# A change to a kernel

A Trainium2 kernel in raw Bass. Each change is traced through the code before it is run; then its result is given, and at the end why.

## The inputs

The reference program's inputs, by name, type and shape:

~~~text
x: float32 [1, 256, 256]
ctx_1024: float32 [1, 4096, 256]
mask_Bx1xS2_bk0: bool [1, 1, 4096]
mask_Bx1xSxS2_bf1: bool [1, 1, 256, 4096]
L0_xattn_W_out: float32 [256, 256]
L0_xattn_scale: float32 []
L0_xattn_log_C: float32 []
L0_attn_w_qkv: float32 [768, 256]
L0_attn_b_qkv: float32 [768]
L0_attn_qn_w: float32 [16]
L0_attn_kn_w: float32 [16]
L0_attn_w_proj: float32 [256, 256]
L0_attn_b_proj: float32 [256]
L0_ffn_weight: float32 [256, 256]
L1_xattn_Wq: float32 [256, 256]
L1_xattn_bq: float32 [256]
L1_xattn_Wk: float32 [256, 256]
L1_xattn_bk: float32 [256]
L1_xattn_Wv: float32 [256, 256]
L1_xattn_bv: float32 [256]
L1_xattn_Wo: float32 [256, 256]
L1_xattn_bo: float32 [256]
L1_attn_Wq: float32 [16, 64, 256]
L1_attn_bq: float32 [16, 64]
L1_attn_Wk: float32 [16, 64, 256]
L1_attn_bk: float32 [16, 64]
L1_attn_Wv: float32 [16, 64, 256]
L1_attn_bv: float32 [16, 64]
L1_attn_proj: float32 [1024, 256]
L1_ffn_g1: float32 [256]
L1_ffn_g2: float32 [256]
L1_ffn_Wq: float32 [256, 256]
L1_ffn_Wkc: float32 [64, 256]
L1_ffn_Wvc: float32 [64, 256]
L1_ffn_Wo: float32 [256, 256]
L1_ffn_Wr: float32 [8, 256]
L1_ffn_expert_bias: float32 [8]
L1_ffn_sW1: float32 [256, 256]
L1_ffn_sW2: float32 [256, 256]
L1_ffn_sW3: float32 [256, 256]
L1_ffn_eW1: float32 [8, 256, 256]
L1_ffn_eW2: float32 [8, 256, 256]
L1_ffn_eW3: float32 [8, 256, 256]
~~~

## The kernel

This version passes the check below. Parts that the changes do not touch are left out, as marked.

~~~python
from contextlib import ExitStack
import numpy as np
import concourse.bass as bass
from concourse import mybir
F32 = mybir.dt.float32
BF16 = mybir.dt.bfloat16
I32 = mybir.dt.int32
U8 = mybir.dt.uint8
ALU = mybir.AluOpType
ACT = mybir.ActivationFunctionType
AX = mybir.AxisListType
P = 128
S = 256
D = 256
S2 = 4096
H = 16
DH = D // H
QT = S // P
KT = D // P
NCH = S2 // P
UNIT_CH = NCH // 2
UNIT_KEYS = UNIT_CH * P
GROUP_CH = 4
GROUPS = UNIT_CH // GROUP_CH
PARTS = 3
MAXROW = 96
# ... lines 27 to 32 stand in the diff
N_EXP = 8
F_H = 4
ROUND = 12582912.0
RSQRT_MAGIC = float(0x5F3759DF)
class Kern:
    def __init__(self, nc, ctx, ins, out):
        self.nc, self.ctx, self.i, self.out = nc, ctx, ins, out
        self.sems = {}
        self.dve_ordered = [0]
# ... lines 42 to 46 left out
    def sem(self, name):
        if name not in self.sems:
            self.sems[name] = self.ctx.enter_context(self.nc.semaphore(name))
        return self.sems[name]
class Order:
    def __init__(self, eng, sem, count):
        self.eng, self.sem, self.count = eng, sem, count
    def link(self, ins):
        self.count[0] += 1
        ins.then_inc(self.sem, 1)
        self.eng.wait_ge(self.sem, self.count[0])
        return self.count[0]
def allocate(k):
    nc = k.nc
    k.kd0 = nc.dram_tensor("k_parts_l0", [H, PARTS * DH, S2], BF16, kind="Internal").ap()
    k.kd1 = nc.dram_tensor("k_parts_l1", [H, PARTS * DH, S2], BF16, kind="Internal").ap()
    k.qd = nc.dram_tensor("q_parts", [2, H, PARTS * DH, S], BF16, kind="Internal").ap()
    k.ps = k.ctx.enter_context(nc.psum_tensor("ps", [P, 8, 512], F32))
    k.x = k.sb("x", [P, QT, D])
# ... lines 66 to 74 left out
    k.xn = k.sb("xn", [P, QT, D])
    k.xnT = k.sb("xnT", [P, KT, S])
    k.o_nat = k.sb("o_nat", [P, QT, D])
# ... lines 78 to 80 left out
    k.q_p = k.sb("q_p", [P, PARTS, KT, S], BF16)
    k.q_all = k.sb("q_all", [P, H, S], BF16)
    k.q_st = k.sb("q_st", [P, 2, S], BF16)
    k.k_st = k.sb("k_st", [P, 4, UNIT_KEYS], BF16)
    k.v_st = k.sb("v_st", [P, 2, NCH, 32])
    k.v_rows = k.sb("v_rows", [P, NCH, D])
    k.v_proj = k.sb("v_proj", [P, NCH, D])
# ... lines 88 to 90 left out
    k.keep = k.sb("keep", [P, NCH])
    k.keep_u8 = k.sb("keep_u8", [P, NCH], U8)
# ... lines 93 to 96 left out
    k.bkv1 = k.sb("bkv1", [1, 2, D])
    k.w1_q = k.sb("w1_q", [P, KT, D])
    k.w1_o = k.sb("w1_o", [P, KT, D])
    k.b1_qo = k.sb("b1_qo", [1, 2, D])
# ... lines 101 to 104 left out
    k.m_blk = k.sb("m_blk", [P, QT, S2 // 512])
    k.m_neg = k.sb("m_neg", [P, QT])
    k.m_res = k.sb("m_res", [P, 2, QT])
    k.m_parts = k.sb("m_parts", [P, QT, PARTS], BF16)
    k.q_m = k.sb("q_m", [P, 2, S], BF16)
    vf = k.v_rows[:, :, :].rearrange("p c d -> p (c d)")
# ... lines 111 to 113 left out
    k.bias_rows = k.sb("bias_rows", [1, 4 * D])
# ... lines 115 to 118 left out
    k.w_out0, k.wk1, k.wv1, k.w_ffn0 = [carve(KT * D).rearrange("p (t n) -> p t n", t=KT) for _ in range(4)]
    k.w_qkv0 = carve(KT * 3 * D).rearrange("p (t n) -> p t n", t=KT)
    k.w_proj0 = carve(H // 4 * D).rearrange("p (t n) -> p t n", t=H // 4)
    k.ctx_blk = carve(KT * CBLK).rearrange("p (t n) -> p t n", t=KT)
    k.kd_r = carve(2 * CBLK).rearrange("p (t n) -> p t n", t=2)
    k.kd_bf = carve(PARTS * CBLK).bitcast(BF16).rearrange("p (b s n) -> p b s n", b=2, s=PARTS)
    k.b_qkv0, k.b_proj0 = k.bias_rows[:, 0:3 * D], k.bias_rows[:, 3 * D:4 * D]
# ... lines 126 to 143 left out
    k.w_qkn = k.sb("w_qkn", [P, 2, DH])
    k.nmax = k.sb("nmax", [P, 2 * H])
    k.sums = k.sb("sums", [P, 2 * H])
    k.inv = k.sb("inv", [P, 2 * H])
    k.w_tern = k.sb("w_tern", [P, KT, D], BF16)
# ... lines 149 to 153 left out
    k.a_q = k.sb("a_q", [P, QT, D], BF16)
# ... lines 155 to 157 left out
    k.q_mask = pf[:, 0:H * S].rearrange("p (h q) -> p h q", q=S)
# ... lines 159 to 161 left out
    k.v_self = pf[:, 6656:7680].rearrange("p (t h n) -> p t h n", t=KT, h=H)
# ... lines 163 to 184 left out
    vp = k.v_proj[:, :, :].rearrange("p c d -> p (c d)")
# ... lines 186 to 188 left out
def layer_norm(k, dve, link, src, dst, done):
# ... lines 190 to 195 left out
    for t in range(QT):
        v.tensor_scalar(dst[:, t, :], src[:, t, :], k.ln_mv[:, t, 0:1], k.rs_y[:, t:t + 1],
                        ALU.subtract, ALU.mult).then_inc(done, 1)
# ... lines 199 to 204 left out
        link(vec.scalar_tensor_tensor(out=t, in0=t, scalar=-0.5, in1=v, op0=ALU.mult, op1=ALU.mult))
        link(vec.scalar_tensor_tensor(out=y, in0=t, scalar=1.5, in1=y, op0=ALU.add, op1=ALU.mult))
# ... lines 207 to 212 left out
def split_q(k, link):
    v = k.nc.vector
    link(v.tensor_copy(k.q_p[:, 0], k.q_f[:, :, :]))
    link(v.tensor_tensor(k.q_r[:, :, :], k.q_f[:, :, :], k.q_p[:, 0], ALU.subtract))
    link(v.tensor_copy(k.q_p[:, 1], k.q_r[:, :, :]))
    return v.tensor_tensor(k.q_p[:, 2], k.q_r[:, :, :], k.q_p[:, 1], ALU.subtract)
def store_q_parts(k, sp, layer):
    split, stored, loaded = k.sem("q_split"), k.sem("q_stored"), k.sem("q_loaded")
    sp.wait_ge(split, layer + 1)
    for p in range(PARTS):
# ... lines 223 to 225 left out
    sp.wait_ge(stored, 16 * PARTS * KT * (layer + 1))
    rows = [(r * DH, r // 2) for r in range(2 * PARTS)] + [(LOROW, 0)]
    for row, p in rows:
        sp.dma_start(k.q_all[row:row + DH, :, :],
                     k.qd[layer, :, p * DH:(p + 1) * DH, :].rearrange("h d q -> d h q")).then_inc(loaded, 16)
    sp.wait_ge(loaded, 16 * len(rows) * (layer + 1))
def load_k_unit(k, sp, kd, h, half, slot, loaded):
    ks = slice(half * UNIT_KEYS, (half + 1) * UNIT_KEYS)
    for r in range(PARTS):
# ... lines 235 to 257 stand in the diff
            link = Order(pool, k.sem("pool_order"), k.pool_ordered).link
            link(g.memset(k.ident[:, :], 0.0))
            link(g.affine_select(out=k.ident[:, :], in_=k.ident[:, :], compare_op=ALU.not_equal, fill=1.0, base=0,
                                 pattern=[[-1, P]], channel_multiplier=1))
            link(g.memset(k.w_proj0[:, :, :], 0.0))
            link(g.memset(k.ones_row[:, :], 1.0))
            link(g.memset(k.ones_sq[:, :], 1.0))
# ... lines 265 to 278 stand in the diff
            one = k.sem("small_in")
# ... lines 280 to 320 stand in the diff
            link = Order(dve, k.sem("dve_order"), k.dve_ordered).link
            dve.wait_ge(k.sem("x_in"), 16)
            layer_norm(k, dve, link, k.x, k.xn, k.sem("xn0"))
            dve.wait_ge(k.sem("pool_order"), 2)
            link(v.tensor_copy(k.ident_bf[:, :], k.ident[:, :]))
            link(v.tensor_reduce(k.quad_sum[:, :], k.ident[:, :].rearrange("p (g j) -> p j g", g=4), AX.X, ALU.add))
            link(v.tensor_reduce(k.head_mask[:, :], k.ident[:, :].rearrange("p (j d) -> p j d", d=DH), AX.X, ALU.add))
            dve.wait_ge(k.sem("small_in"), 48)
            link(v.tensor_scalar(k.keep[:, :], k.keep_u8[:, :], -1.0, 1.0, ALU.mult, ALU.add))
            dve.wait_ge(k.sem("pool_order"), 6)
            for b in range(2):
                link(v.tensor_copy(k.v_st[:, b, :, DH], k.keep[:, :]))
            dve.wait_ge(k.sem("xnT_ps"), 1)
# ... lines 334 to 348 stand in the diff
            pe.wait_ge(k.sem("xn0"), QT)
            transpose_rows(k, k.xn, 0, k.sem("xnT_ps"))
def stage_cross0(k):
    nc, i = k.nc, k.i
    probs = k.probs[:, :, :, :]
    s = {n: k.sem("a_" + n) for n in (
        "scores", "tanh", "exp", "pv", "staged", "acc_copied", "sel", "o_read", "rec", "blk_in",
# ... lines 356 to 361 stand in the diff
        @block.sync
        def _(sp):
            ctx_blocks = i["ctxT"].rearrange("(t p) n -> p t n", p=P)
            def body(it, more):
                for j in range(4):
                    if more:
                        sp.wait_ge(s["scores"], it * 16 + 4 * (j + 1))
                        load_k_unit(k, sp, k.kd0, 2 * it + 2 + j // 2, j % 2, j, k_in[j])
                    if j < 2:
                        sp.wait_ge(s["kd_split"], 2 * it + j + 1)
                        for p in (1, 2, 0):
                            sp.dma_start(k.kd1[8 * j:8 * j + 8, p * DH:(p + 1) * DH, bass.ds(sp.snap(it * CBLK), CBLK)],
                                         k.kd_bf[:, j, p, :]).then_inc(kd_out[j], 16)
                if more:
# ... lines 376 to 389 stand in the diff
            def stage(h, b, fresh):
                if not fresh:
                    pool.wait_ge(s["pv"], 2 * h - 2)
# ... lines 393 to 400 stand in the diff
        @block.scalar
        def _(act):
            a = nc.scalar
            def body(it, first):
                for j in range(4):
                    u = 4 * it + j
                    for g in range(GROUPS):
                        act.wait_ge(s["scores"], 4 * u + g + 1)
                        if g == 0 and not (first and j < 2):
                            act.wait_ge(s["pv"], u - 1)
                        a.activation(probs[:, j % 2, 4 * g:4 * g + 4, :], scores_bank(g), ACT.Tanh).then_inc(s["tanh"], 1)
                    act.wait_ge(s["tanh"], 4 * u + 4)
                    a.activation(probs[:, j % 2], probs[:, j % 2], ACT.Exp, bias=k.neg_cap[:, 0:1], scale=k.cap[:, 0:1]
                                 ).then_inc(s["exp"], 1)
            body(0, True)
            with act.Fori(1, H // 2) as it:
                body(it, False)
        @block.tensor
        def _(pe):
            t = nc.tensor
            def qk(it, j, g, first):
# ... lines 422 to 433 left out
                last.then_inc(s["scores"], 1)
# ... lines 435 to 452 left out
            def project(it, j, first):
# ... lines 454 to 465 left out
                else:
                    for m in range(2):
                        ch = 2 * (j - 2) + m
                        o = k.ps[:, bank, m * D:(m + 1) * D]
# ... lines 470 to 473 left out
            def body(it, first):
                for j in range(4):
                    pit, pj = (it - 1, 3) if j == 0 else (it, j - 1)
                    for g, cs in enumerate([[], [0, 1], [2], [3]]):
                        qk(it, j, g, first)
                        for c in cs:
                            if not (first and j == 0):
                                pv(pit, pj, c, first)
                    if j == 1 and not first:
                        sel(2 * it - 1, 1)
# ... lines 484 to 489 stand in the diff
            for c in range(4):
                pv(H // 2 - 1, 3, c, False)
            sel(H - 1, 1)
        @block.vector
        def _(dve):
            v = nc.vector
            def split_k(it, j, first):
# ... lines 497 to 500 left out
                if not first:
                    dve.wait_ge(kd_out[j], 16 * PARTS * it)
                v.tensor_copy(k.kd_bf[:, j, 0, :], src).then_inc(s["kd_ops"], 1)
                dve.wait_ge(s["kd_ops"], base + 1)
                v.tensor_tensor(k.kd_r[:, j, :], src, k.kd_bf[:, j, 0, :], ALU.subtract).then_inc(s["kd_ops"], 1)
# ... lines 506 to 508 left out
                v.tensor_tensor(k.kd_bf[:, j, 2, :], k.kd_r[:, j, :], k.kd_bf[:, j, 1, :], ALU.subtract).then_inc(s["kd_split"], 1)
            def body(it, first):
                for j in range(4):
                    if j % 2 == 0 and not (first and j == 0):
                        copy_acc(2 * it - 1 + j // 2, (j // 2 + 1) % 2)
                    if j == 1 and not first:
                        normalise(2 * it - 1, 1)
                    if j == 3:
                        normalise(2 * it, 0)
                    if j < 2:
                        split_k(it, j, first)
                    else:
                        dve.wait_ge(s["proj"], 4 * it + j + 1)
                        v.tensor_copy(k.v_proj[:, bass.ds(4 * it + 2 * (j - 2), 2), :],
                                      k.ps[:, 6 + j % 2, :].rearrange("p (c d) -> p c d", d=D)).then_inc(s["v_copied"], 1)
            def copy_acc(h, b):
                dve.wait_ge(s["pv"], 2 * h + 2)
                v.tensor_copy(k.acc_sb[:, b, :], k.ps[:, 4 + b, 0:S]).then_inc(s["acc_copied"], 1)
            def normalise(h, b):
                o = k.ps[:, 4 + b, S:S + 32 * QT].rearrange("p (q n) -> p q n", q=QT)
                dve.wait_ge(s["sel"], h + 1)
                v.reciprocal(k.rec[:, b, :], o[:, :, DH]).then_inc(s["rec"], 1)
# ... lines 531 to 537 stand in the diff
            normalise(H - 1, 1)
def rows_linear(k, src, n_k, w, bias, bank, done):
    t = k.nc.tensor
    for q in range(QT):
        o = k.ps[:, bank, q * D:(q + 1) * D]
        for c in range(n_k):
            last = t.matmul(o, src[:, c, q * P:(q + 1) * P], w[:, c, :], start=(c == 0),
                            stop=(bias is None and c == n_k - 1))
# ... lines 546 to 548 left out
def update_pe(k, pe, tag, src, n_k, w, bias, turn, norm=True):
    if turn:
# ... lines 551 to 556 left out
def update_dve(k, dve, link, tag, turn, norm=True):
    v = k.nc.vector
    if turn:
# ... lines 560 to 568 left out
class Small:
    def __init__(self, k, heads, step, causal, q_of, k_of, v_of, out_of, interleave=1):
# ... lines 571 to 575 left out
        self.pairs = [(h0 + r, q) for h0 in range(0, heads, 2 * step) for r in range(step) for q in range(QT)]
        k.small_pairs += len(self.pairs)
    def tiles(self, q):
        return q + 1 if self.causal else QT
def small_pe(k, pe, a):
    t = k.nc.tensor
    s = {n: k.sem("small_" + n) for n in ("S", "exp", "pn", "PT", "PT_copied", "out")}
    def scores(n):
        h0, q = a.pairs[n]
        nk = a.tiles(q) * P
        if n >= 2:
            pe.wait_ge(s["exp"], 2 * (a.base + n - 1))
        for e in range(2):
            o = k.ps[:, n % 2, e * S:e * S + nk]
            last = t.matmul(o, a.q_of(h0 + e * a.step, q), a.k_of(h0 + e * a.step, nk), start=True, stop=not a.causal)
            if a.causal:
                last = t.matmul(o[:, nk - P:nk], k.ident_bf[:, :], k.causal[:, :], start=False, stop=True)
        last.then_inc(s["S"], 1)
    def turn(n):
        h0, q = a.pairs[n]
        pe.wait_ge(s["pn"], 2 * (a.base + n + 1))
        if n >= 2:
            pe.wait_ge(s["PT_copied"], a.base + n - 1)
        for e in range(2):
            for c in range(a.tiles(q)):
                last = t.transpose(k.ps[:, 2 + n % 2, (2 * e + c) * P:(2 * e + c + 1) * P],
                                   k.sp_rows[:, n % 2, e, c * P:(c + 1) * P], k.ident[:, :])
        last.then_inc(s["PT"], 1)
    def values(n):
        h0, q = a.pairs[n]
        pe.wait_ge(s["PT_copied"], a.base + n + 1)
        for e in range(2):
            for r in range(a.interleave):
                for c in range(a.tiles(q)):
                    cols = k.sp_T[:, n % 2, (2 * e + c) * P:(2 * e + c + 1) * P].rearrange("p (m r) -> p m r", r=a.interleave)
                    last = t.matmul(a.out_of(h0 + e * a.step, q, r), a.v_of(h0 + e * a.step, c), cols[:, :, r],
                                    start=(c == 0), stop=(c == a.tiles(q) - 1))
# ... lines 613 to 624 stand in the diff
    s = {n: k.sem("small_" + n) for n in ("max", "exp", "PT", "PT_copied", "out")}
    def copy_turned(n):
        q = a.pairs[n][1]
        nk = a.tiles(q) * P
        act.wait_ge(s["PT"], a.base + n + 1)
        if n >= 2:
            act.wait_ge(s["out"], a.base + n - 1)
        sc.activation(k.sp_T[:, n % 2, :].rearrange("p (e m) -> p e m", e=2)[:, :, 0:nk],
                      k.ps[:, 2 + n % 2, :].rearrange("p (e m) -> p e m", e=2)[:, :, 0:nk], ACT.Copy).then_inc(s["PT_copied"], 1)
    for n, (h0, q) in enumerate(a.pairs):
# ... lines 635 to 644 left out
    copy_turned(len(a.pairs) - 1)
def small_dve(k, dve, a):
    v = k.nc.vector
    s = {n: k.sem("small_" + n) for n in ("S", "max", "exp", "pn", "inv")}
    def row_max(n):
        q = a.pairs[n][1]
        nk = a.tiles(q) * P
        dve.wait_ge(s["S"], a.base + n + 1)
# ... lines 653 to 668 stand in the diff
    att = Small(k, H, 1, False,
                q_of=lambda h, q: k.q_mask[:, h, q * P:(q + 1) * P],
                k_of=lambda h, nk: k.kT_self[:, h // 8, 0:nk],
                v_of=lambda h, c: k.v_self[:, c, h, :],
                out_of=lambda h, q, r: k.ps[32 * (h % 4):32 * (h % 4) + 32, 4 + h // 8, (h // 4 % 2) * S + q * P:(h // 4 % 2) * S + (q + 1) * P])
    with nc.Block() as block:
        @block.gpsimd
# ... lines 676 to 678 left out
        def _(pe):
            update_pe(k, pe, "a", k.oT, KT, k.w_out0, None, True)
            pe.wait_ge(k.sem("a_xnT"), 1)
            for q in range(QT):
                for c in range(KT):
                    t.matmul(k.ps[:, 3 + q, :], k.xnT[:, c, q * P:(q + 1) * P], k.w_qkv0[:, c, 0:2 * D], start=(c == 0), stop=False)
                last = t.matmul(k.ps[:, 3 + q, :], k.ones_row[0:1, 0:P], k.b_qkv0[0:1, 0:2 * D], start=False, stop=True)
            last.then_inc(k.sem("b_qk"), 1)
            rows_linear(k, k.xnT, KT, k.w_qkv0[:, :, 2 * D:3 * D], k.b_qkv0[0:1, 2 * D:3 * D], 5, k.sem("b_v"))
# ... lines 688 to 690 left out
            for q in range(QT):
                for half in range(2):
                    for c in range(KT):
                        last = t.transpose(k.ps[:, half, c * S + q * P:c * S + (q + 1) * P],
                                           k.qk[:, q, half * D + c * P:half * D + (c + 1) * P], k.ident[:, :])
            last.then_inc(k.sem("b_qkT"), 1)
            pe.wait_ge(k.sem("b_kT"), 1)
            pe.wait_ge(k.sem("b_qm_dve"), H // 2)
            pe.wait_ge(k.sem("b_qm_act"), H // 2)
            pe.wait_ge(k.sem("b_v_in"), 1)
            small_pe(k, pe, att)
            update_pe(k, pe, "b", k.oT_pad, 4, k.w_proj0, k.b_proj0[0:1, :], False, norm=False)
# ... lines 703 to 713 left out
        def _(act):
# ... lines 715 to 717 left out
            for h in range(8, H):
                sc.activation(k.q_mask[:, h, :], k.ps[:, 0, S:2 * S], ACT.Copy, scale=k.head_mask[:, h - 8:h - 7]).then_inc(k.sem("b_qm_act"), 1)
            small_act(k, act, att)
        @block.vector
        def _(dve):
            link = Order(dve, k.sem("dve_order"), k.dve_ordered).link
            update_dve(k, dve, link, "a", True)
            vec.tensor_reduce(k.w_sum[:, :], k.w_ffn0[:, :, :].rearrange("p t n -> p (t n)"), AX.X, ALU.add,
# ... lines 726 to 735 left out
            link(vec.tensor_scalar(k.w_qkn[:, 0, :], k.w_qkn[:, 0, :], 1.0 / np.sqrt(DH), None, ALU.mult))
            heads = k.qk[:, :, :].rearrange("p t (h d) -> p (t h) d", d=DH)
            link(vec.tensor_tensor(heads, heads, k.rs_y[:, :].unsqueeze(2).to_broadcast([P, 4 * H, DH]), ALU.mult))
            for q in range(QT):
                row = k.qk[:, q, :].rearrange("p (s h d) -> p s h d", s=2, d=DH)
                vec.tensor_tensor(row, row, k.w_qkn[:, :, :].unsqueeze(2).to_broadcast([P, 2, H, DH]), ALU.mult).then_inc(k.sem("b_qkn"), 1)
            dve.wait_ge(k.sem("b_qkT"), 1)
            vec.tensor_copy(k.kT_self[:, :, :].rearrange("p t n -> p (t n)"), k.ps[:, 1, :]).then_inc(k.sem("b_kT"), 1)
            dve.wait_ge(k.sem("b_qm_act"), H // 2)
# ... lines 745 to 747 left out
            link(vec.tensor_scalar(k.w_scale[:, :], k.ps[:, 7, 0:1], 1.0 / (D * D), 1e-8, ALU.mult, ALU.add))
            link(vec.reciprocal(k.w_inv[:, :], k.w_scale[:, :]))
            link(vec.tensor_scalar(k.w_ffn0[:, :, :], k.w_ffn0[:, :, :], k.w_inv[:, 0:1], ROUND, ALU.mult, ALU.add))
            link(vec.tensor_scalar(k.w_ffn0[:, :, :], k.w_ffn0[:, :, :], -ROUND, 1.0, ALU.add, ALU.min))
            link(vec.tensor_scalar(k.w_tern[:, :, :], k.w_ffn0[:, :, :], -1.0, None, ALU.max))
            small_dve(k, dve, att)
            dve.wait_ge(k.sem("small_out"), att.base + len(att.pairs))
# ... lines 755 to 769 left out
            for q in range(QT):
                link(vec.scalar_tensor_tensor(out=k.x[:, q, :], in0=k.ps[:, 3, q * D:(q + 1) * D], scalar=k.a_scale[:, q:q + 1],
# ... lines 772 to 776 left out
def stage_cross1_prepare(k):
    nc = k.nc
    with nc.Block() as block:
# ... lines 780 to 784 left out
        def _(pool):
            g = nc.gpsimd
            link = Order(pool, k.sem("pool_order"), k.pool_ordered).link
# ... lines 788 to 791 left out
        def _(act):
            act.wait_ge(k.sem("d_mask_in"), 16)
            for q in range(QT):
                nc.scalar.activation(k.mask_bias[:, q, :], k.mask_u8[:, q, :], ACT.Copy, scale=-MASKED, bias=MASKED,
                                     accum_out=k.mask_sum[:, q:q + 1]).then_inc(k.sem("d_bias"), 1)
        @block.vector
        def _(dve):
            v = nc.vector
            link = Order(dve, k.sem("dve_order"), k.dve_ordered).link
            dve.wait_ge(k.sem("d_bias"), QT)
            link(v.tensor_scalar(k.any_keep[:, :], k.mask_sum[:, :], MASKED * (S2 - 0.5), 1.0 / np.sqrt(DH), ALU.is_gt, ALU.mult))
# ... lines 803 to 806 left out
            for q in range(QT):
                v.tensor_scalar(k.xn[:, q, :], k.ps[:, 3, q * D:(q + 1) * D], k.any_keep[:, q:q + 1], None, ALU.mult).then_inc(k.sem("d_q_rows"), 1)
# ... lines 809 to 812 left out
        def _(pe):
            rows_linear(k, k.xnT, KT, k.w1_q, k.b1_qo[0:1, 0, :], 3, k.sem("d_q"))
# ... lines 815 to 818 left out
def stage_cross1(k):
    nc = k.nc
    groups = 2 * GROUPS
    m_blocks = S2 // 512
# ... lines 823 to 829 left out
    s = {n: k.sem("d_" + n) for n in (
        "scores", "exp", "pv", "q_staged", "v_staged", "m_scores", "m_read", "m_ops", "m_parts",
# ... lines 832 to 836 left out
    def pairs_of_heads(eng, body):
        body(0, True, False)
        with eng.Fori(1, H // 2 - 1) as it:
            body(it, False, False)
        body(H // 2 - 1, False, True)
    with nc.Block() as block:
        @block.sync
        def _(sp):
# ... lines 845 to 851 left out
            with sp.Fori(1, H // 2) as it:
                for b in range(2):
                    sp.wait_ge(s["m_read"], n_m * 2 * it + n_m * (b - 1))
                    load_q(2 * it + b, b)
                    for j in (2 * b, 2 * b + 1):
                        sp.wait_ge(s["scores"], 16 * it - 16 + 4 * (j + 1))
                        load_k_unit(k, sp, k.kd1, 2 * it + b, j % 2, j, k_in[j])
        @block.gpsimd
        def _(pool):
            g = nc.gpsimd
            def stage(h, b, fresh):
                if not fresh:
                    pool.wait_ge(s["scores"], groups * h - groups)
# ... lines 865 to 867 left out
                g.tensor_copy(k.v_st[:, b, :, 0:DH], k.v_proj[:, :, bass.ds(h * DH, DH)]).then_inc(s["v_staged"], 1)
            stage(0, 0, True)
            stage(1, 1, True)
            with pool.Fori(1, H // 2) as it:
# ... lines 872 to 874 left out
        def _(act):
            def body(it, first, last):
                for b in range(2):
                    for g in range(groups):
                        n = 16 * it + 8 * b + g
                        act.wait_ge(s["scores"], n + 1)
                        if not (first and b == 0):
                            act.wait_ge(s["pv"], n - groups + 1)
                        nc.scalar.activation(probs[:, g], scores_bank(g), ACT.Exp).then_inc(s["exp"], 1)
                        if g == 1 and not (first and b == 0):
                            copy_acc(2 * it + b - 1, 1 - b)
                    if not (last and b == 1):
                        m_rows(2 * it + b + 1, 1 - b)
            def m_rows(h, b):
                act.wait_ge(s["m_turned"], h + 1)
                act.wait_ge(s["q_staged"], h + 1)
                nc.scalar.activation(k.q_st[MAXROW:LOROW, b, :].rearrange("p (t n) -> p t n", t=QT),
                                     k.ps[MAXROW:LOROW, 4:4 + QT, MT0:MT0 + P], ACT.Copy).then_inc(s["m_rows"], 1)
            def copy_acc(h, b):
                act.wait_ge(s["pv"], groups * h + groups)
                nc.scalar.activation(k.acc_sb[:, b, :], k.ps[:, 4 + b, 0:S], ACT.Copy).then_inc(s["acc_copied"], 1)
            m_rows(0, 0)
            pairs_of_heads(act, body)
            copy_acc(H - 1, 1)
        @block.tensor
        def _(pe):
            t = nc.tensor
            def m_scores(it, b, idx, masked, first):
                h = 2 * it + b
                blk, q = divmod(idx, QT)
                half = blk // (m_blocks // 2)
                if idx == 0:
                    pe.wait_ge(qm_in[b], 16 * (it + 1))
                if idx % (n_m // 2) == 0:
                    pe.wait_ge(k_in[2 * b + half], 16 * K_LOADS * (it + 1))
# ... lines 910 to 912 left out
                key0 = (blk % (m_blocks // 2)) * 512
                last = t.matmul(o, k.q_m[0:MAXROW, b, q * P:(q + 1) * P], k.k_st[0:MAXROW, 2 * b + half, key0:key0 + 512],
                                start=True, stop=not masked)
                if masked:
                    last = t.matmul(o, k.ident_bf[:, :], k.mask_bias[:, q, blk * 512:(blk + 1) * 512], start=False, stop=True)
# ... lines 918 to 924 left out
            def qk(it, b, g, masked, first):
# ... lines 926 to 943 left out
                last.then_inc(s["scores"], 1)
# ... lines 945 to 961 left out
            def all_heads(masked):
# ... lines 963 to 967 left out
                def body(it, first, last):
                    for b in range(2):
                        nit, nb = (it, 1) if b == 0 else (it + 1, 0)
                        more = not (last and b == 1)
                        for g in range(groups):
                            m_now = [M_EARLY + sum(m_beside[:g]) + n for n in range(m_beside[g])] if more else []
                            qk(it, b, g, masked, first)
                            for idx in m_now[:1]:
                                m_scores(nit, nb, idx, masked, False)
                            if g >= PV_LAG:
                                pv(it, b, g - PV_LAG, first)
                            for idx in m_now[1:]:
                                m_scores(nit, nb, idx, masked, False)
                            if g == 2 and not (first and b == 0):
                                sel(2 * it + b - 1, 1 - b)
                        for g in range(groups - PV_LAG, groups):
                            pv(it, b, g, first)
                        if not last:
                            for idx in range(M_EARLY):
                                m_scores(it + 1, b, idx, masked, False)
                        if more:
                            m_turn(nit, nb)
                pairs_of_heads(pe, body)
                sel(H - 1, 1)
# ... lines 992 to 997 left out
        def _(dve):
            v = nc.vector
            def m_read(h, idx):
                blk, q = divmod(idx, QT)
                dve.wait_ge(s["m_scores"], n_m * h + idx + 1)
                v.tensor_reduce(k.m_blk[:, q, blk:blk + 1], k.ps[:, 6 + idx % 2, :], AX.X, ALU.max).then_inc(s["m_read"], 1)
            def m_parts(h):
# ... lines 1005 to 1010 left out
                v.tensor_tensor(k.m_res[:, 0, :], k.m_neg[:, :], k.m_parts[:, :, 0], ALU.subtract).then_inc(s["m_ops"], 1)
# ... lines 1012 to 1014 left out
                v.tensor_tensor(k.m_parts[:, :, 2], k.m_res[:, 0, :], k.m_parts[:, :, 1], ALU.subtract).then_inc(s["m_parts"], 1)
            def normalise(h, b):
# ... lines 1017 to 1020 left out
                v.tensor_tensor(k.o_nat[:, :, bass.ds(h * DH, DH)], o[:, :, 0:DH],
                                k.rec[:, b, :].unsqueeze(2).to_broadcast([P, QT, DH]), ALU.mult).then_inc(s["o_read"], 1)
# ... lines 1023 to 1025 left out
            def body(it, first, last):
                for b in range(2):
                    h = 2 * it + b
                    if not (last and b == 1):
                        for idx in range(M_EARLY + sum(m_beside[0:4])):
                            m_read(h + 1, idx)
                    if not (first and b == 0):
                        normalise(h - 1, 1 - b)
                    if not (last and b == 1):
                        for idx in range(M_EARLY + sum(m_beside[0:4]), n_m):
                            m_read(h + 1, idx)
                        m_parts(h + 1)
            pairs_of_heads(dve, body)
            normalise(H - 1, 1)
def load_late_weights(k, sp):
# ... lines 1041 to 1051 left out
    for half in range(2):
        sp.dma_start(k.f_wkc[:, :, half * E_DH:(half + 1) * E_DH],
# ... lines 1054 to 1058 left out
    sp.dma_start(k.f_be, i["L1_ffn_expert_bias"].unsqueeze(0)).then_inc(done, 16)
# ... lines 1060 to 1065 left out
    link(v.scalar_tensor_tensor(out=k.rs_v[:, 0:QT], in0=k.rs_t[:, 0:QT], scalar=1e-6, in1=k.ln_mv[:, :, 1],
                                op0=ALU.add, op1=ALU.add))
# ... lines 1068 to 1075 left out
def stage_self1(k):
# ... lines 1077 to 1099 left out
    with nc.Block() as block:
# ... lines 1101 to 1112 left out
        def _(pool):
            g = nc.gpsimd
            link = Order(pool, k.sem("pool_order"), k.pool_ordered).link
# ... lines 1116 to 1123 left out
        def _(pe):
            update_pe(k, pe, "d", k.oT, KT, k.w1_o, k.b1_qo[0:1, 1, :], True)
            pe.wait_ge(k.sem("d_xnT"), 1)
            pe.wait_ge(k.sem("e_w_in"), 16 * 7)
            for n, (w, m) in enumerate(jobs):
                if n >= 4:
                    wait_evacuated(pe, n)
                if w < 2:
                    for half in range(2):
                        tile = 2 * m + half
                        for c in range(KT):
                            last = t.matmul(k.ps[:, 4 + n % 4, half * S:(half + 1) * S], k.e_w[:, w, c, tile * P:(tile + 1) * P],
                                            k.xnT[:, c, :], start=(c == 0), stop=(c == KT - 1))
                else:
                    cols = slice((m % 2) * 512, (m % 2 + 1) * 512)
                    for c in range(KT):
                        t.matmul(k.ps[:, 4 + n % 4, :], k.xnT[:, c, (m // 2) * P:(m // 2 + 1) * P], k.e_w[:, w, c, cols],
                                 start=(c == 0), stop=False)
                    last = t.matmul(k.ps[:, 4 + n % 4, :], k.ones_row[0:1, 0:P], k.e_bv[0:1, cols], start=False, stop=True)
# ... lines 1143 to 1145 left out
            pe.wait_ge(k.sem("pool_order"), k.pool_ordered[0] - 3)
            small_pe(k, pe, causal)
            pe.wait_ge(k.sem("e_oT"), 1)
            for q in range(QT):
                for c in range(E_T):
                    last = t.matmul(k.ps[:, 1, q * D:(q + 1) * D], k.e_oT[:, q * 8:(q + 1) * 8, :, c], k.e_proj[:, c, :],
# ... lines 1152 to 1203 left out
        def _(act):
            for n in by_act:
                w, m = jobs[n]
                act.wait_ge(k.sem("e_job"), n + 1)
                if w == 1:
                    for half in range(2):
                        ins = sc.activation(k.e_kT[:, 2 * m + half, :], k.ps[:, 4 + n % 4, half * S:(half + 1) * S], ACT.Identity,
                                            bias=k.e_bqk[:, 1, 2 * m + half:2 * m + half + 1])
                else:
                    ins = sc.activation(k.e_v[:, m // 2, (m % 2) * 512:(m % 2 + 1) * 512], k.ps[:, 4 + n % 4, :], ACT.Copy,
# ... lines 1214 to 1217 left out
            sc.activation(k.f_kT, k.ps[:, 5, 0:S], ACT.Copy).then_inc(k.sem("f_qkv"), 1)
            sc.activation(k.f_v, k.ps[:, 6, 0:2 * E_DH].rearrange("p (t n) -> p t n", t=KT), ACT.Copy).then_inc(k.sem("f_qkv"), 1)
# ... lines 1220 to 1233 left out
        def _(dve):
            link = Order(dve, k.sem("dve_order"), k.dve_ordered).link
            update_dve(k, dve, link, "d", True)
            dve.wait_ge(k.sem("e_w_in"), 16 * 7)
            for n in by_dve:
                w, m = jobs[n]
                dve.wait_ge(k.sem("e_job"), n + 1)
                if w == 0:
                    for half in range(2):
                        ins = v.tensor_scalar(k.e_qT[:, 2 * m + half, :], k.ps[:, 4 + n % 4, half * S:(half + 1) * S],
                                              k.e_bqk[:, 0, 2 * m + half:2 * m + half + 1], 1.0 / np.sqrt(E_DH), ALU.add, ALU.mult)
# ... lines 1245 to 1249 left out
            dve.wait_ge(k.sem("small_out"), causal.base + len(causal.pairs))
# ... lines 1251 to 1262 left out
            dve.wait_ge(k.sem("small_out"), latent.base + len(latent.pairs))
# ... lines 1264 to 1273 left out
            of_row = lambda a: a.unsqueeze(2).to_broadcast([P, QT, N_EXP])
            v.tensor_tensor(k.f_lg[:, :, :], k.f_lg[:, :, :], of_row(k.f_w[:, 3, :]), ALU.subtract).then_inc(k.sem("g_lg"), 1)
# ... lines 1276 to 1279 left out
            for q in range(QT):
                others = k.f_rw[:, q, :].unsqueeze(1).to_broadcast([P, N_EXP, N_EXP])
                own = k.f_rw[:, q, :].unsqueeze(2).to_broadcast([P, N_EXP, N_EXP])
                link(v.tensor_tensor(k.f_gt[:, q], others, own, ALU.is_gt))
                link(v.tensor_tensor(k.f_eq[:, q], others, own, ALU.is_equal))
            dve.wait_ge(k.sem("pool_order"), k.pool_ordered[0])
            link(v.tensor_tensor(k.f_eq[:, :, :, :], k.f_eq[:, :, :, :], k.f_low[:, :, :].unsqueeze(1).to_broadcast([P, QT, N_EXP, N_EXP]), ALU.mult))
# ... lines 1287 to 1292 left out
            v.tensor_tensor(k.f_w[:, 0, :], k.f_p[:, 1, :], k.f_p[:, 0, :], ALU.subtract).then_inc(k.sem("g_diff"), 1)
# ... lines 1294 to 1310 left out
            for n in range(N_EXP + 1):
# ... lines 1312 to 1316 left out
                for q in range(QT):
                    v.scalar_tensor_tensor(out=k.x[:, q, :], in0=k.ps[:, 4 + n % 2, q * D:(q + 1) * D],
# ... lines 1319 to 1332 left out
def lay_out(inputs):
    a = {n: np.asarray(v) for n, v in inputs.items()}
    out = {n: a[n] for n in ("x", "ctx_1024", "L1_xattn_bk", "L1_xattn_bv")}
    out["L0_xattn_scale"] = a["L0_xattn_scale"].reshape(1, 1)
    out["L0_xattn_log_C"] = a["L0_xattn_log_C"].reshape(1, 1)
    out["mask_bk0_by_chunk"] = a["mask_Bx1xS2_bk0"].reshape(NCH, P).T
    out["ctxT"] = _t(a["ctx_1024"][0])
    for n in ("L0_attn_b_qkv", "L0_attn_b_proj", "L0_attn_qn_w", "L0_attn_kn_w", "L1_xattn_bq", "L1_xattn_bo",
              "mask_Bx1xSxS2_bf1"):
        out[n] = a[n]
    for n, c in (("bq", "cols"), ("bk", "cols"), ("bv", "row")):
        b = a["L1_attn_" + n].reshape(-1)
        out[f"L1_attn_{n}_{c}"] = b.reshape(E_T, P).T if c == "cols" else b[None]
    for n in ("Wq", "Wk", "Wv"):
        out[f"L1_attn_{n}T"] = _t(a["L1_attn_" + n].reshape(2 * E_T * E_DH, D))
# ... lines 1348 to 1356 left out
def kernel(**inputs):
# ... lines 1358 to 1365 left out
    out = nc.dram_tensor("out", (1, S, D), F32, kind="ExternalOutput").ap()
# ... lines 1367 to 1369 left out
~~~

## The check

Each version is built for the chip and then run in the instruction-level simulator with its race detector on. The run must end, and the outputs must be finite and agree with the reference within bounds. A version can fail by a data race, a semaphore race, a deadlock, NaN or inf, wrong values, a read of memory that it has not written, or a refusal by the build. The simulator fills memory that was never written with NaN and refuses most reads of bytes that still belong to an earlier tile. The race detector takes semaphore waits and drains, with what follows from them, as order. Queue order serves between TensorE's matmuls and transposes, except in the row-tile case below; on another engine it does not order a compute instruction's write after an earlier compute instruction's read, whatever the distance. It also counts as data races, when nothing orders them, two engines on one PSUM bank and 32-partition quadrant, reads included; two matmuls from different row tiles of one tiling mode into one bank and quadrant; and two Pool instructions in which different Q7 cores both read or both write the same 16 partitions, the cores being counted from each operand's start partition. A wait on an engine's compute instruction covers its earlier compute instructions. Most reads of SBUF or PSUM bytes last written under another tensor's name are refused, padding included.

## Change 1, to the kernel above

~~~diff
--- before.py
+++ after.py
@@ -27,6 +27,7 @@
 LOROW = MAXROW + PARTS
 STACK = LOROW + DH
 KSPLIT = 1024
+SPLITS = S2 // KSPLIT
 CBLK = 512
 E_T = 8
 E_DH = 64
@@ -235,23 +236,49 @@
         sp.dma_start(k.k_st[2 * DH * r:2 * DH * (r + 1), slot, :], kd[h, 0:2 * DH, ks]).then_inc(loaded, 16)
     sp.dma_start(k.k_st[LOROW:STACK, slot, :], kd[h, 2 * DH:3 * DH, ks]).then_inc(loaded, 16)
 K_LOADS = PARTS + 1
+def store_k_parts(k, sp, n, parts):
+    t, b = divmod(n, SPLITS)
+    sp.wait_ge(k.sem("k0_split"), n + 1)
+    for p in range(PARTS):
+        sp.dma_start(k.kd0[t * 8:(t + 1) * 8, p * DH:(p + 1) * DH, b * KSPLIT:(b + 1) * KSPLIT],
+                     parts[:, p, :]).then_inc(k.sem(f"k0_stored{n % 2}"), 16)
+def load_ctx_rows(k, eng, half):
+    cols = slice(half * D // 2, (half + 1) * D // 2)
+    eng.dma_start(k.v_rows[:, :, cols], k.i["ctx_1024"].rearrange("a (c p) d -> p (a c) d", p=P)[:, :, cols]
+                  ).then_inc(k.sem(f"ctx_in{half}"), 16)
+def load_early_weights(k, sp):
+    i, w2 = k.i, k.sem("w2_in")
+    sp.dma_start(k.w_out0[:, :, :], i["L0_xattn_W_outT"].rearrange("(t p) n -> p t n", p=P)).then_inc(w2, 16)
+    sp.dma_start(k.w_qkv0[:, :, :], i["L0_attn_w_qkvT"].rearrange("(t p) n -> p t n", p=P)).then_inc(w2, 16)
+    sp.dma_start(k.b_qkv0[:, :], i["L0_attn_b_qkv"].unsqueeze(0)).then_inc(w2, 16)
+    sp.dma_start(k.b_proj0[:, :], i["L0_attn_b_proj"].unsqueeze(0)).then_inc(w2, 16)
+    sp.dma_start(k.w_qkn[:, 0, :], i["L0_attn_qn_w"].unsqueeze(0).to_broadcast([P, DH])).then_inc(w2, 16)
+    sp.dma_start(k.w_qkn[:, 1, :], i["L0_attn_kn_w"].unsqueeze(0).to_broadcast([P, DH])).then_inc(w2, 16)
+    sp.dma_start(k.w_ffn0[:, :, :], i["L0_ffn_weightT"].rearrange("(t p) n -> p t n", p=P)).then_inc(w2, 16)
+    sp.dma_start(k.w1_q[:, :, :], i["L1_xattn_WqT"].rearrange("(t p) n -> p t n", p=P)).then_inc(w2, 16)
+    sp.dma_start(k.w1_o[:, :, :], i["L1_xattn_WoT"].rearrange("(t p) n -> p t n", p=P)).then_inc(w2, 16)
+    sp.dma_start(k.b1_qo[0:1, 0, :], i["L1_xattn_bq"].unsqueeze(0)).then_inc(w2, 16)
+    sp.dma_start(k.b1_qo[0:1, 1, :], i["L1_xattn_bo"].unsqueeze(0)).then_inc(w2, 16)
+    for m in range(4):
+        sp.dma_start(k.w_proj0[32 * m:32 * m + DH, :, :],
+                     i["L0_attn_w_projT"].rearrange("(g m d) n -> m d g n", m=4, d=DH)[m]).then_inc(w2, 16)
 def stage_prepare(k):
     nc, i = k.nc, k.i
-    n_blk = S2 // KSPLIT
+    n_blk = SPLITS
     blk = k.probs[:, 0].rearrange("p c q -> p (c q)").rearrange("p (b n) -> p b n", n=KSPLIT)
     res = k.probs[:, 1].rearrange("p c q -> p (c q)")[:, 0:2 * KSPLIT].rearrange("p (b n) -> p b n", n=KSPLIT)
-    parts = k.v_proj[:, 0:12].rearrange("p c q -> p (c q)").bitcast(BF16).rearrange("p (b s n) -> p b s n", b=2, s=PARTS)
+    parts = k.v_proj[:, 0:24].rearrange("p c q -> p (c q)").bitcast(BF16).rearrange("p (b s n) -> p b s n", b=SPLITS, s=PARTS)
     with nc.Block() as block:
         @block.sync
         def _(sp):
             sp.dma_start(k.x[:, :, :], i["x"].rearrange("a (t p) d -> p (a t) d", p=P)).then_inc(k.sem("x_in"), 16)
-            for n in range(KT * n_blk):
-                t, b = divmod(n, n_blk)
-                if n >= 4:
-                    sp.wait_ge(k.sem("k0_split"), n - 3)
-                sp.dma_start(blk[:, n % 4], i["ctxT"][t * P:(t + 1) * P, b * KSPLIT:(b + 1) * KSPLIT]
-                             ).then_inc(k.sem(f"ctxT_in{n % 4}"), 16)
+            for n in range(n_blk):
+                sp.dma_start(blk[:, n], i["ctxT"][0:P, n * KSPLIT:(n + 1) * KSPLIT]).then_inc(k.sem(f"ctxT_in{n}"), 16)
             store_q_parts(k, sp, 0)
+            for n in range(n_blk):
+                store_k_parts(k, sp, n, parts[:, n])
+            for b in range(2):
+                sp.wait_ge(k.sem(f"k0_stored{b}"), 16 * PARTS * n_blk // 2)
         @block.gpsimd
         def _(pool):
             g = nc.gpsimd
@@ -265,14 +292,6 @@
             link(g.memset(k.v_st[:, :, :, :], 0.0))
             link(g.memset(k.k_st[MAXROW:LOROW, :, :], 1.0))
             link(g.memset(k.q_all[MAXROW:LOROW, :, :], 0.0))
-            for n in range(KT * n_blk):
-                t, b = divmod(n, n_blk)
-                pool.wait_ge(k.sem("k0_split"), n + 1)
-                for p in range(PARTS):
-                    g.dma_start(k.kd0[t * 8:(t + 1) * 8, p * DH:(p + 1) * DH, b * KSPLIT:(b + 1) * KSPLIT],
-                                parts[:, n % 2, p, :]).then_inc(k.sem(f"k0_stored{n % 2}"), 16)
-            for b in range(2):
-                pool.wait_ge(k.sem(f"k0_stored{b}"), 16 * PARTS * KT * n_blk // 2)
         @block.scalar
         def _(act):
             a = nc.scalar
@@ -280,41 +299,22 @@
             act.dma_start(k.l0_scale[:, :], i["L0_xattn_scale"].to_broadcast([P, 1])).then_inc(one, 16)
             act.dma_start(k.l0_logc[:, :], i["L0_xattn_log_C"].to_broadcast([P, 1])).then_inc(one, 16)
             act.dma_start(k.keep_u8[:, :], i["mask_bk0_by_chunk"]).then_inc(one, 16)
-            act.dma_start(k.v_rows[:, :, :], i["ctx_1024"].rearrange("a (c p) d -> p (a c) d", p=P)).then_inc(k.sem("ctx_in"), 16)
-            act.dma_start(k.w_out0[:, :, :], i["L0_xattn_W_outT"].rearrange("(t p) n -> p t n", p=P)).then_inc(k.sem("w1_in"), 16)
+            load_ctx_rows(k, act, 0)
             act.dma_start(k.wk1[:, :, :], i["L1_xattn_WkT"].rearrange("(t p) n -> p t n", p=P)).then_inc(k.sem("w1_in"), 16)
             act.dma_start(k.wv1[:, :, :], i["L1_xattn_WvT"].rearrange("(t p) n -> p t n", p=P)).then_inc(k.sem("w1_in"), 16)
             act.dma_start(k.bkv1[0:1, 0, :], i["L1_xattn_bk"].unsqueeze(0)).then_inc(k.sem("w1_in"), 16)
             act.dma_start(k.bkv1[0:1, 1, :], i["L1_xattn_bv"].unsqueeze(0)).then_inc(k.sem("w1_in"), 16)
-            w2 = k.sem("w2_in")
-            act.dma_start(k.w_qkv0[:, :, :], i["L0_attn_w_qkvT"].rearrange("(t p) n -> p t n", p=P)).then_inc(w2, 16)
-            act.dma_start(k.b_qkv0[:, :], i["L0_attn_b_qkv"].unsqueeze(0)).then_inc(w2, 16)
-            act.dma_start(k.b_proj0[:, :], i["L0_attn_b_proj"].unsqueeze(0)).then_inc(w2, 16)
-            act.dma_start(k.w_qkn[:, 0, :], i["L0_attn_qn_w"].unsqueeze(0).to_broadcast([P, DH])).then_inc(w2, 16)
-            act.dma_start(k.w_qkn[:, 1, :], i["L0_attn_kn_w"].unsqueeze(0).to_broadcast([P, DH])).then_inc(w2, 16)
-            act.dma_start(k.w_ffn0[:, :, :], i["L0_ffn_weightT"].rearrange("(t p) n -> p t n", p=P)).then_inc(w2, 16)
-            act.dma_start(k.w1_q[:, :, :], i["L1_xattn_WqT"].rearrange("(t p) n -> p t n", p=P)).then_inc(w2, 16)
-            act.dma_start(k.w1_o[:, :, :], i["L1_xattn_WoT"].rearrange("(t p) n -> p t n", p=P)).then_inc(w2, 16)
-            act.dma_start(k.b1_qo[0:1, 0, :], i["L1_xattn_bq"].unsqueeze(0)).then_inc(w2, 16)
-            act.dma_start(k.b1_qo[0:1, 1, :], i["L1_xattn_bo"].unsqueeze(0)).then_inc(w2, 16)
-            act.wait_ge(k.sem("pool_order"), 3)
-            for m in range(4):
-                act.dma_start(k.w_proj0[32 * m:32 * m + DH, :, :],
-                              i["L0_attn_w_projT"].rearrange("(g m d) n -> m d g n", m=4, d=DH)[m]).then_inc(w2, 16)
             act.wait_ge(one, 48)
             a.activation(k.cap[:, :], k.l0_logc[:, :], ACT.Exp).then_inc(k.sem("cap"), 1)
             act.wait_ge(k.sem("cap"), 1)
             a.activation(k.neg_cap[:, :], k.cap[:, :], ACT.Copy, scale=-1.0).then_inc(k.sem("cap"), 1)
-            for n in range(KT * n_blk):
-                act.wait_ge(k.sem(f"ctxT_in{n % 4}"), 16 * (n // 4 + 1))
-                if n >= 2:
-                    act.wait_ge(k.sem(f"k0_stored{n % 2}"), 16 * PARTS * (n // 2))
-                a.activation(parts[:, n % 2, 0, :], blk[:, n % 4], ACT.Copy).then_inc(k.sem("k0_hi"), 1)
-                act.wait_ge(k.sem("k0_res"), n + 1)
-                a.activation(parts[:, n % 2, 1, :], res[:, n % 2], ACT.Copy).then_inc(k.sem("k0_mid"), 1)
-            act.wait_ge(k.sem("w1_in"), 80)
-            act.wait_ge(k.sem("w2_in"), 16 * 14)
-            act.wait_ge(k.sem("ctx_in"), 16)
+            for n in range(n_blk + 1):
+                if n < n_blk:
+                    act.wait_ge(k.sem(f"ctxT_in{n}"), 16)
+                    a.activation(parts[:, n, 0, :], blk[:, n], ACT.Copy).then_inc(k.sem("k0_hi"), 1)
+                if n >= 1:
+                    act.wait_ge(k.sem("k0_res"), n)
+                    a.activation(parts[:, n - 1, 1, :], res[:, (n - 1) % 2], ACT.Copy).then_inc(k.sem("k0_mid"), 1)
         @block.vector
         def _(dve):
             v = nc.vector
@@ -334,15 +334,17 @@
             link(v.tensor_scalar(k.q_f[:, :, :].rearrange("p c q -> p (c q)"), k.ps[:, 0, :], k.l0_scale[:, 0:1],
                                  1.0 / np.sqrt(DH), ALU.mult, ALU.mult))
             split_q(k, link).then_inc(k.sem("q_split"), 1)
-            for n in range(KT * n_blk):
-                dve.wait_ge(k.sem("k0_hi"), n + 1)
-                if n >= 2:
-                    dve.wait_ge(k.sem("k0_split"), n - 1)
-                v.tensor_tensor(res[:, n % 2], blk[:, n % 4], parts[:, n % 2, 0, :], ALU.subtract
-                                ).then_inc(k.sem("k0_res"), 1)
-                dve.wait_ge(k.sem("k0_mid"), n + 1)
-                v.tensor_tensor(parts[:, n % 2, 2, :], res[:, n % 2], parts[:, n % 2, 1, :], ALU.subtract
-                                ).then_inc(k.sem("k0_split"), 1)
+            for n in range(n_blk + 1):
+                if n < n_blk:
+                    dve.wait_ge(k.sem("k0_hi"), n + 1)
+                    if n >= 2:
+                        dve.wait_ge(k.sem("k0_split"), n - 1)
+                    v.tensor_tensor(res[:, n % 2], blk[:, n], parts[:, n, 0, :], ALU.subtract
+                                    ).then_inc(k.sem("k0_res"), 1)
+                if n >= 1:
+                    dve.wait_ge(k.sem("k0_mid"), n)
+                    v.tensor_tensor(parts[:, n - 1, 2, :], res[:, (n - 1) % 2], parts[:, n - 1, 1, :], ALU.subtract
+                                    ).then_inc(k.sem("k0_split"), 1)
         @block.tensor
         def _(pe):
             pe.wait_ge(k.sem("pool_order"), 2)
@@ -356,6 +358,9 @@
         "proj", "v_copied", "kd_ops", "kd_split")}
     k_in = [k.sem(f"a_k_in{j}") for j in range(4)]
     kd_out = [k.sem(f"a_kd_out{j}") for j in range(2)]
+    late = k.v_proj[:, 8:NCH].rearrange("p c q -> p (c q)")
+    late_parts = late[:, 0:PARTS * KSPLIT].bitcast(BF16).rearrange("p (b s n) -> p b s n", b=2, s=PARTS)
+    late_blk = late[:, PARTS * KSPLIT:2 * PARTS * KSPLIT].rearrange("p (b n) -> p b n", n=KSPLIT)
     def scores_bank(g):
         return k.ps[:, 2 * (g % 2):2 * (g % 2) + 2, :].rearrange("p b (c q) -> p (b c) q", q=S)
     with nc.Block() as block:
@@ -376,14 +381,29 @@
                     sp.wait_ge(s["proj"], 4 * it + 4)
                     sp.dma_start(k.ctx_blk[:, :, :], ctx_blocks[:, :, bass.ds(sp.snap(it * CBLK + CBLK), CBLK)]
                                  ).then_inc(s["blk_in"], 16)
+            def load_split(n):
+                sp.dma_start(late_blk[:, n % 3], i["ctxT"][P:2 * P, n * KSPLIT:(n + 1) * KSPLIT]).then_inc(k.sem(f"ctxT_in{n}"), 16)
             for j in range(4):
                 load_k_unit(k, sp, k.kd0, j // 2, j % 2, j, k_in[j])
             sp.dma_start(k.ctx_blk[:, :, :], ctx_blocks[:, :, 0:CBLK]).then_inc(s["blk_in"], 16)
-            with sp.Fori(0, H // 2 - 1) as it:
+            for n in range(3):
+                load_split(n)
+            load_ctx_rows(k, sp, 1)
+            for n in range(2):
+                store_k_parts(k, sp, SPLITS + n, late_parts[:, n])
+            load_split(3)
+            load_early_weights(k, sp)
+            body(0, True)
+            for n in range(2, SPLITS):
+                store_k_parts(k, sp, SPLITS + n, late_parts[:, n % 2])
+            for b in range(2):
+                sp.wait_ge(k.sem(f"k0_stored{b}"), 16 * PARTS * SPLITS)
+            with sp.Fori(1, H // 2 - 1) as it:
                 body(it, True)
             body(H // 2 - 1, False)
             for j in range(2):
                 sp.wait_ge(kd_out[j], 16 * PARTS * (H // 2))
+            sp.wait_ge(k.sem("w2_in"), 16 * 15)
         @block.gpsimd
         def _(pool):
             g = nc.gpsimd
@@ -393,8 +413,10 @@
                 g.tensor_tensor(k.v_st[:, b, :, 0:DH], k.v_rows[:, :, bass.ds(h * DH, DH)],
                                 k.keep[:, :].unsqueeze(2).to_broadcast([P, NCH, DH]), ALU.mult).then_inc(s["staged"], 1)
                 g.tensor_copy(k.q_st[0:STACK, b, :], k.q_all[0:STACK, h, :]).then_inc(s["staged"], 1)
+            pool.wait_ge(k.sem("ctx_in0"), 16)
             stage(0, 0, True)
             stage(1, 1, True)
+            pool.wait_ge(k.sem("ctx_in1"), 16)
             with pool.Fori(1, H // 2) as it:
                 stage(2 * it, 0, False)
                 stage(2 * it + 1, 1, False)
@@ -484,6 +506,7 @@
                     if j == 3:
                         sel(2 * it, 0)
                     project(it, j, first)
+            pe.wait_ge(k.sem("w1_in"), 64)
             body(0, True)
             with pe.Fori(1, H // 2) as it:
                 body(it, False)
@@ -531,7 +554,23 @@
                 dve.wait_ge(s["rec"], h + 1)
                 v.tensor_tensor(k.o_nat[:, :, bass.ds(h * DH, DH)], o[:, :, 0:DH],
                                 k.rec[:, b, :].unsqueeze(2).to_broadcast([P, QT, DH]), ALU.mult).then_inc(s["o_read"], 1)
+            link = Order(dve, k.sem("dve_order"), k.dve_ordered).link
+            def split_late(n):
+                x, parts = late_blk[:, n % 3], late_parts[:, n % 2]
+                dve.wait_ge(k.sem(f"ctxT_in{n}"), 32)
+                if n >= 2:
+                    dve.wait_ge(k.sem(f"k0_stored{n % 2}"), 16 * PARTS * (SPLITS // 2 + n // 2))
+                link(v.tensor_copy(parts[:, 0], x))
+                link(v.tensor_tensor(x, x, parts[:, 0], ALU.subtract))
+                link(v.tensor_copy(parts[:, 1], x))
+                v.tensor_tensor(parts[:, 2], x, parts[:, 1], ALU.subtract).then_inc(k.sem("k0_split"), 1)
+            for n in range(2):
+                split_late(n)
             body(0, True)
+            for n in range(2, SPLITS):
+                split_late(n)
+            for b in range(2):
+                dve.wait_ge(k.sem(f"k0_stored{b}"), 16 * PARTS * SPLITS)
             with dve.Fori(1, H // 2) as it:
                 body(it, False)
             copy_acc(H - 1, 1)
@@ -613,12 +652,13 @@
         last.then_inc(s["out"], 1)
     n_pairs = len(a.pairs)
     scores(0)
+    scores(1)
     for n in range(n_pairs):
-        if n + 1 < n_pairs:
-            scores(n + 1)
+        if n + 2 < n_pairs:
+            scores(n + 2)
+        turn(n)
         if n >= 1:
             values(n - 1)
-        turn(n)
     values(n_pairs - 1)
 def small_act(k, act, a):
     sc = k.nc.scalar
@@ -653,16 +693,17 @@
         v.tensor_reduce(k.nmax[:, 2 * n:2 * n + 2], k.ps[:, n % 2, :].rearrange("p (e m) -> p e m", e=2)[:, :, 0:nk],
                         AX.X, ALU.max, negate=True).then_inc(s["max"], 1)
     row_max(0)
+    row_max(1)
     for n, (h0, q) in enumerate(a.pairs):
         nk = a.tiles(q) * P
-        if n + 1 < len(a.pairs):
-            row_max(n + 1)
         dve.wait_ge(s["exp"], 2 * (a.base + n + 1))
         v.reciprocal(k.inv[:, 2 * n:2 * n + 2], k.sums[:, 2 * n:2 * n + 2]).then_inc(s["inv"], 1)
         dve.wait_ge(s["inv"], a.base + n + 1)
         for e in range(2):
             v.tensor_scalar(k.sp_rows[:, n % 2, e, 0:nk], k.sp_rows[:, n % 2, e, 0:nk],
                             k.inv[:, 2 * n + e:2 * n + e + 1], None, ALU.mult).then_inc(s["pn"], 1)
+        if n + 2 < len(a.pairs):
+            row_max(n + 2)
 def stage_self0(k):
     nc = k.nc
     vec, sc, t = nc.vector, nc.scalar, nc.tensor
~~~

### Trace

Step 1. Hunks in order.
- Constants: `SPLITS = S2 // KSPLIT` = 4.
- Helpers `store_k_parts`, `load_ctx_rows` and `load_early_weights`. `stage_prepare` now splits only ctxT rows 0..127, in 4 blocks; `parts` grows to `v_proj[:, 0:24]`.
- Pool's `kd0` stores go; SP makes them.
- ACT: half of `v_rows` is loaded here, the `w2_in` loads leave, and the end waits on `w1_in`, `w2_in` and `ctx_in` go.
- DVE: the prepare split is software-pipelined.
- `stage_cross0`: `late`, `late_parts`, `late_blk` in `v_proj[:, 8:NCH]`; SP loads and stores the second half and peels `body(0, True)`; Pool waits for `ctx_in0/1`; PE waits for `w1_in`; DVE runs `split_late`.
- `small_pe` and `small_dve`: scores and maxima run two pairs ahead, and `turn(n)` precedes `values(n-1)`.

Step 2. Sizes. `v_proj` holds 32·256 = 8192 floats per partition. `parts` is 24·256 = 6144 floats = 12288 bf16 = 4·3·1024, exact. `late` is 6144 floats; `late_parts` takes 3072 floats = 6144 bf16 = 2·3·1024, and `late_blk` takes 3072 = 3·1024. `blk` is 4·1024 in `probs[:, 0]` (16·256), so all four blocks have a slot. No allocation grows.

Step 3. Does the prepare pipeline hang or overwrite `res`? ACT: n=0 hi0; n=1 hi1, waits `k0_res`≥1, mid0; n=2 hi2, waits 2, mid1; n=4 waits 4, mid3. DVE: n=0 waits hi 1, writes res0; n=1 waits hi 2, writes res1, waits mid 1, split0; n=2 waits hi 3 and `k0_split`≥1, then writes res slot 0. Slot 0 was read by mid0 (waited at n=1) and by split0 (waited just now). At n=3, `k0_split`≥2 covers split1. At n=4 only split3 remains. The counts agree and no cycle forms.

Step 4. Prepare stores. `store_k_parts(n)` waits `k0_split`≥n+1, whose increment follows DVE's waits on mid and its own part 2. The final SP wait is 16·3·4//2 = 96 on each `k0_stored`, from two blocks of 48. SP first runs `store_q_parts`, needing `q_split`, which DVE posts before the split loop; DVE needs nothing from the stores now, since `parts` has four slots.

Step 5. Removed waits. `w1_in`: `wk1`, `wv1` and two `bkv1` rows give 64, and `pe.wait_ge(k.sem("w1_in"), 64)` precedes PE's first projection. `ctx_in0` is waited before `stage(0)`. Columns 0..127 are heads 0..7, and stages 0 and 1 read columns 0..31; `ctx_in1` is waited before the loop that reaches head 8. `w2_in`: eleven loads plus four `w_proj0` loads = 15, matched by `16 * 15` at the end of SP's block. ACT's `pool_order` 3 guarded the memset of `w_proj0` before its DMA; Pool's `link` waits on that memset, and the load now sits in the next block.

Is any of those destinations used by something else during cross0? They were loaded in prepare and had to survive cross0 before, so no tenant of theirs can be live in it. The line where `carve` gets its base is left out.

Step 6. Late split, semaphore values. `ctxT_in{n}` stands at 16 after prepare; `load_split(n)` makes it 32, and DVE waits 32. `k0_split` stands at 4; SP's store n=4 waits 5 and n=5 waits 6. `k0_stored0` stands at 96; store 4 brings 144, and `split_late(2)` waits 16·3·(2+1) = 144. `split_late(3)` also waits 144, on `k0_stored1`. Stores 6 and 7 bring both to 192 = 16·PARTS·SPLITS. Store 6 cannot add early, since it needs `k0_split` 7, after `split_late(2)`; so 144 cannot be met by mixed increments.

Slot reuse: `load_split(3)` writes `late_blk[:, 0]` after SP has waited `k0_split`≥6, so split 0 is finished. Inside `split_late` every dependent pair is separated by `link`; the last operation increments `k0_split` and is seen by DVE through the store's semaphore.

Step 7. Can DVE's `v_proj` copies hit the late area? Copies write chunks `4*it + 2*(j-2)`, two each: it=0 gives 0..3, it=1 gives 4..7, it=2 gives 8..11. Late data begins at chunk 8. DVE waits 192 on both `k0_stored` before `dve.Fori(1, ...)`, so all stores have read their parts, and split 3's reads precede through `k0_split`.

Step 8. Deadlock across engines in cross0. SP: loads, then waits `k0_split` 5 and 6 (DVE's first two splits, depending only on issued loads), then `body(0, True)` waiting for scores up to 16, `kd_split` 1 and 2, `proj` 4. DVE runs `body(0, True)` after splits 0 and 1; its `kd_out` wait is skipped by `if not first`. PE's first trip uses the first four K units and `ctx_blk`, issued before the stores. DVE then needs `k0_stored` 144 from stores already issued; split 3 needs `load_split(3)`, also issued. DVE's wait for 192 needs SP past `body(0)`, which needs only `kd_split` 2 and `proj` 4 from the first trip. No cycle.

Step 9. Does SP load a K row of `kd0` not yet stored? `body(it)` loads heads 2·it+2 and 2·it+3: it=0 gives 2 and 3, in the t=0 half. Heads 8 and up come at it=3, after SP's wait for 192. The late stores write heads 8..15, disjoint from heads 0..3 being read. `sp.snap` with a Python int already occurs in `body(H // 2 - 1, False)`. The second-half stores move to SP without cast: bf16 to bf16, as the Trainium skill's DMA page asks of HWDGE.

Step 10. `small_pe`. `scores(n+2)` writes bank n%2 after `exp` ≥ 2·(base+n+1), that is both exps of pair n; those follow the maximum of pair n. `turn(n)` waits `pn`, and the copy of pair n-2 before reusing its bank. `values(n-1)` waits `PT_copied` base+n. By hand: scores 0, 1; scores 2 needs exp 0; turn 0 needs pn 0; scores 3 needs exp 1, whose max 1 DVE made at the start; turn 1; values 0. DVE after pn 0 does `row_max(2)`, waiting S 3, issued before turn 0. `copy_turned(n)` needs `values(n-2)`, which PE issues in trip n-1. The last trip, n=15: no scores, turn 15, values 14, then values 15.

ACT's loop at lines 635 to 644 is left out. With `copy_turned(n-1)` on either side of exp n, PE already has turn n-1 issued before `scores(n+2)`, so neither order makes a cycle. `nmax` has 32 columns for 16 pairs, so running ahead reuses none. The first `scores(1)` was already issued without a wait in the old trip 0, ahead of `turn(0)`, so its bank sees no earlier writer than before.

Step 11. Weighing. No count, slot or wait disagrees in the printed lines. The riskiest new access is the late split living in `v_proj` chunks 8..31 while the projection fills that tensor; it is closed by DVE's wait for `16 * PARTS * SPLITS` before its loop. The remaining doubt is in ACT's unseen small loop and the carved areas. The forecast is a pass.

Verdict before the run: it passes the check (chance of passing: 88 in 100).

### Result

The version passed the check.

## Why change 1 passed

A near version failed with a semaphore race:

~~~text
SemaphoreRace: SP (I-266) increments semaphore 113:ctx_in from 16 to 32 and is not ordered after Pool (I-464)'s wait for it >= 16, which can be met by Activation (I-116) (incremented it to 16) and also by this update: on hardware the wait may pass after either.
~~~

From that version to this one:

~~~diff
--- before.py
+++ after.py
@@ -246,5 +246,5 @@
     cols = slice(half * D // 2, (half + 1) * D // 2)
     eng.dma_start(k.v_rows[:, :, cols], k.i["ctx_1024"].rearrange("a (c p) d -> p (a c) d", p=P)[:, :, cols]
-                  ).then_inc(k.sem("ctx_in"), 16)
+                  ).then_inc(k.sem(f"ctx_in{half}"), 16)
 def load_early_weights(k, sp):
     i, w2 = k.i, k.sem("w2_in")
@@ -414,8 +414,8 @@
                                 k.keep[:, :].unsqueeze(2).to_broadcast([P, NCH, DH]), ALU.mult).then_inc(s["staged"], 1)
                 g.tensor_copy(k.q_st[0:STACK, b, :], k.q_all[0:STACK, h, :]).then_inc(s["staged"], 1)
-            pool.wait_ge(k.sem("ctx_in"), 16)
+            pool.wait_ge(k.sem("ctx_in0"), 16)
             stage(0, 0, True)
             stage(1, 1, True)
-            pool.wait_ge(k.sem("ctx_in"), 32)
+            pool.wait_ge(k.sem("ctx_in1"), 16)
             with pool.Fori(1, H // 2) as it:
                 stage(2 * it, 0, False)
~~~

The place that could most easily have broken is the split load of `v_rows`. ACT issues columns 0..127 in `stage_prepare` and, since the change drops its closing `ctx_in` wait, nothing there waits for them. SP issues columns 128..255 in `stage_cross0`, in the block where Pool waits for the first half before `stage(0, 0, True)`.

In the near version both loads incremented `ctx_in`. The message says that SP's step from 16 to 32 is not ordered after Pool's wait for 16, so either load can meet that wait. The Trainium skill's DMA page gives the chip's side: engines post their +1s independently, so two DMAs in flight on one semaphore can reach 16 together before either has landed. Pool could then stage columns 0..31 from stale bytes (not run).

The passing version names the semaphore `k.sem(f"ctx_in{half}")` and waits `ctx_in0` for 16 and then `ctx_in1` for 16. Each name has one 16-count load, so 16 means that this half has landed. The deciding rule comes from the message and is backed by that page: a wait must not be reachable by an increment that it does not count and that is ordered neither after the wait nor after the increments it counts.

The base kernel had one `ctx_in` load, and ACT waited for it inside `stage_prepare`.

The trace in hindsight. The forecast was right. Step 5 decided it: it matches each half's wait to its readers. It never asks why the two halves need separate names, which is the fault of the near version, and step 11 names another access, the late split in `v_proj`, as riskiest.

Step 8 has one false phrase: "which needs only `kd_split` 2 and `proj` 4". SP's `body(0, True)` also waits `scores` up to 16, as the step itself lists earlier. PE issues the last scores before the last projection, so no cycle follows.

The pass settles, for the simulator, the doubts that rested on left-out lines: the `carve` base in step 5 and ACT's loop in step 10.

To carry over. When one DMA load is split between two issuing engines, check whether both parts increment one semaphore while a consumer waits on a partial count; give each part its own semaphore unless the later one's increment is ordered after that wait or after the increments that the wait counts.
